# A change to a kernel

A Trainium2 kernel in raw Bass. Each change is traced through the code before it is run; then its result is given, and at the end why.

## The inputs

From the reference program:

~~~python
kernel_name = 'mk_gnn_preln_d4_gnn_r8_c2b613'
~~~

The reference program's inputs, by name, type and shape:

~~~text
x: float32 [1250, 512]
src: int32 [20000]
dst: int32 [20000]
edge_type_2: int32 [20000]
edge_weight: float32 [20000]
node_vec: float32 [1250]
L0_gnn_basis1: float32 [30, 512, 512]
L0_gnn_att1: float32 [2, 30]
L0_gnn_gate_w1: float32 [2, 512, 1]
L0_gnn_root1: float32 [512, 512]
L0_gnn_bias1: float32 [512]
L0_gnn_basis2: float32 [30, 512, 512]
L0_gnn_att2: float32 [2, 30]
L0_gnn_gate_w2: float32 [2, 512, 1]
L0_gnn_root2: float32 [512, 512]
L0_gnn_bias2: float32 [512]
L1_gnn_W0_1: float32 [512, 512]
L1_gnn_W1_1: float32 [512, 512]
L1_gnn_b1: float32 [512]
L1_gnn_W0_2: float32 [512, 512]
L1_gnn_W1_2: float32 [512, 512]
L1_gnn_b2: float32 [512]
L2_gnn_Ws_self: float32 [3, 512, 512]
L2_gnn_Ws_neigh: float32 [3, 512, 512]
L2_gnn_bs: float32 [3, 512]
L3_gnn_W: float32 [4, 512, 128]
L3_gnn_a: float32 [4, 256]
~~~

## The kernel

This version passes the check below. Parts that the changes do not touch are left out, as marked.

~~~python
from contextlib import ExitStack
import numpy as np
import concourse.bass as bass
from concourse import mybir
F32 = mybir.dt.float32
F32R = mybir.dt.float32r
BF16 = mybir.dt.bfloat16
I32 = mybir.dt.int32
U8 = mybir.dt.uint8
ALU = mybir.AluOpType
ACT = mybir.ActivationFunctionType
AX = mybir.AxisListType
NODES, H, EDGES, HEADS, LAT = 1250, 512, 20000, 4, 128
P = 125
NT = NODES // P
# ... lines 16 to 22 left out
PW = 2 * P
# ... lines 24 to 29 left out
BASES = 30
# ... lines 31 to 34 left out
SLOPE = 0.2
RGCN0, RGCN1, CONV0, CONV1, SAGE0, SAGE1, SAGE2, GAT = range(8)
# ... lines 37 to 45 left out
def z_before(l):
    return NT * sum(rels(m) for m in range(l))
def layer_of_z(q):
    return next(l for l in range(GAT + 1) if q < z_before(l + 1))
def splits_before(l):
    return NT * sum(rels(m) for m in range(l) if not is_conv(m))
def rest_tiles_before(l):
    return NT * sum(not is_conv(m) for m in range(l))
def rest_before(l):
    return NT * sum(rels(m) for m in range(l) if not is_conv(m))
def loads_before(l):
    return sum(7 if m == RGCN0 else 4 if m in (RGCN1, GAT) else 3 for m in range(l))
# ... lines 58 to 66 left out
def build(nc, a, out):
    ctx = ExitStack()
    with ctx:
        def sb(name, shape, dt=F32):
            return ctx.enter_context(nc.sbuf_tensor(name, shape, dt))
        def sem(name):
            return ctx.enter_context(nc.semaphore(name))
# ... lines 74 to 81 left out
        x_d = scratch("x_resid", [3, NODES, H], F32)
        hin_d = scratch("conv_in", [NODES, H], F32)
        rows_d = scratch("gat_rows", [8, NODES], F32)
        Z_AT, T_AT, SELF_AT, WTS_AT, WORK_AT, SUM_AT, RING_AT, HT_AT, BIAS_AT, END = (
            0, 20480, 26736, 31856, 38000, 41072, 45168, 50168, 51168, 52192)
        arena_at = -(-nc.sbuf_base // 32) * 32
        arena = sb("arena", [128, END])
# ... lines 89 to 92 left out
        wts_flat = arena[:, WTS_AT:WTS_AT + 3 * KT * H]
# ... lines 94 to 99 left out
        bias = arena[:, BIAS_AT:BIAS_AT + 2 * H].rearrange("p (n f) -> p n f", n=2)
# ... lines 101 to 104 left out
        rest_slab = nc.alloc_sbuf_tensor_at("rest_slab", [P, NODES], F32, offset=arena_at + 4 * (WTS_AT + KT * H))
# ... lines 106 to 149 left out
        raw_rows = arena[0:P, RING_AT + 2864:RING_AT + 2864 + 5 * PW].rearrange("p (v n c) -> p v n c", v=5, n=2)
        raw_count = arena[0:P, RING_AT + 4114:RING_AT + 4239].bitcast(BF16).rearrange("p (n c) -> p n c", n=2)
        raw_wbf = arena[0:P, RING_AT + 4240:RING_AT + 4320].bitcast(BF16)
        raw_wrest = arena[0:P, RING_AT + 4320:RING_AT + 4480]
        zfull = arena[:, 0:NT * H].rearrange("p (k f) -> p k f", k=NT)
        adjacency = arena[0:P, 5120:17620].rearrange("p (t n) -> p t n", t=NT)
        sums = arena[0:P, SUM_AT:SUM_AT + 6250].bitcast(BF16).rearrange("p (k n) -> p k n", k=NT)
        z_sage = rounded("z_sage", [128, 2, NT, H], 0)
        counts = rounded("counts", [128, NT, NODES], 10240)
        total = sums
        hh = arena[:, 0:NT * HEADS * (LAT + 1)].rearrange("p (t h f) -> p t h f", t=NT, h=HEADS)
# ... lines 161 to 172 stand in the diff
        prod = arena[:, T_AT + 3072:T_AT + 4096].rearrange("p (n f) -> p n f", n=2)
# ... lines 174 to 180 stand in the diff
        iota_c = sb("iota_c", [128, 128], BF16)
        table = sb("table", [128, 2, TILE_CHUNKS, 4])
        node_bf = sb("node_bf", [128, 2, NT // 2, 2, 4], BF16)
        coef_bf = sb("coef_bf", [128, 2, NT // 2, 5, 4], BF16)
        weight_rest = sb("weight_rest", [128, 2, NT // 2, 4])
        att = sb("att", [128, 2, 2 * BASES])
        gate_w = sb("gate_w", [128, 2, KT, 2])
        gates = sb("gates", [128, 2, 2])
        score_w = sb("score_w", [128, KT, 8])
        top = sb("top", [128, HEADS, NT])
        far = sb("far", [128, 1])
# ... lines 192 to 199 left out
        ps = ctx.enter_context(nc.psum_tensor("ps", [128, 8, 512], F32))
# ... lines 201 to 258 left out
        zact_mm = sem("zact_mm")
        zact_out = sem("zact_out")
# ... lines 261 to 266 left out
        x_stored = [sem(f"x_stored{n}") for n in range(2)]
# ... lines 268 to 280 left out
        score_row = sem("score_row")
        columns_ready = sem("columns_ready")
        score_copied = sem("score_copied")
        adrow_mm = sem("adrow_mm")
        adrow_ready = sem("adrow_ready")
        headrow_mm = sem("headrow_mm")
        headrow_ready = sem("headrow_ready")
        masked = sem("masked")
        top_ready = sem("top_ready")
        top_transposed = sem("top_transposed")
        top_row = sem("top_row")
# ... lines 292 to 300 stand in the diff
        head_out = sem("head_out")
        stored = sem("stored")
        def basis2_buffer(n):
            n = n % 4 if n < SUMS_EARLY else n % 2
            return basis2_near[:, n] if n < 2 else basis2_far[:, n]
        def hT_tile(g):
            l, t = divmod(g, NT)
            if l == RGCN1:
                return wts_flat[:, KT * P * t:KT * P * (t + 1)].rearrange("p (k c) -> p k c", k=KT) if t < 8 else hT[:, t - 8]
            if l == GAT:
                at = 22740 + KT * P * t if t < 7 else 47322 + KT * P * (t - 7)
                return arena[:, at:at + KT * P].rearrange("p (k c) -> p k c", k=KT)
            return hT[:, g % 2]
# ... lines 314 to 323 stand in the diff
            return eng.value_load(overflow[0:1, 0:1], min_val=0, max_val=1)
        def rows(ap2d, t):
            return ap2d[t * P:(t + 1) * P, :]
        def agg_before(l):
            return NT * l
        def wait_tiles(eng, n):
            if n <= NT * GAT:
                eng.wait_ge(zvec_mm, n)
            else:
                eng.wait_ge(zact_mm, z_before(GAT) + n - NT * GAT)
        def wait_z_empty(eng, q):
            l = layer_of_z(q)
            if is_conv(l) or l == GAT:
                eng.wait_ge(zact_out, q + 1)
            else:
                eng.wait_ge(split_done, splits_before(l) + q - z_before(l) + 1)
        MOST_ROWS = 120
        @block.sync
        def _(sp):
# ... lines 343 to 347 left out
            def load_basis2(n):
                b, kh = divmod(n, 2)
# ... lines 350 to 354 left out
            for n in range(NBAS):
                kh, m = divmod(n, BASES)
                j, q = divmod(m, 2)
# ... lines 358 to 383 left out
            def load_rests(l):
                wait_tiles(sp, NT * (l + 1))
                for n in range(NT * rels(l)):
                    t, r = divmod(n, rels(l))
# ... lines 388 to 403 left out
            sp.wait_ge(hin_stored, 16 * NT)
            for n in range(2):
                half = slice(5 * n, 5 * n + 5)
                move(adjacency[:, half].rearrange("p t n -> p (t n)"), weight_d[:, 25 * n:25 * n + 25, :].rearrange("p m c -> p (m c)"), adjacency_in)
            with sp.If(general != 0):
                sp.wait_ge(agg_mm, agg_before(SAGE0))
                for k in range(NT):
                    if k:
                        sp.wait_ge(degree_used, k)
                    sp.dma_start(rest_slab[:, :].rearrange("p (m c) -> p m c", c=PW), total_d[:, 5 * k:5 * k + 5, :]).then_inc(degree_in, 16)
                sp.wait_ge(degree_used, NT)
# ... lines 415 to 429 stand in the diff
                        sp.wait_ge(attn, i)
                    k = i % NT
                    sp.dma_start(total_row.rearrange("p (m c) -> p m c", c=PW), total_d[:, 5 * k:5 * k + 5, :]).then_inc(total_in, 16)
                    if i % NT == TOP_ROWS_AT + 3 and 1 <= i // NT < HEADS - 1:
                        load_head_rows(i // NT + 1)
                for h in range(HEADS):
                    store_head(h)
            with sp.Else():
                store_head(0)
                load_head_rows(2)
                store_head(1)
                load_head_rows(3)
                store_head(2)
                store_head(3)
            sp.wait_ge(stored, 32 * HEADS)
        @block.gpsimd
        def _(pool):
            pool.dma_start(att[:, 0, :], a["L0_gnn_att1"].rearrange("r b -> (r b)").partition_broadcast(128)).then_inc(att_in, 16)
            pool.dma_start(att[:, 1, :], a["L0_gnn_att2"].rearrange("r b -> (r b)").partition_broadcast(128)).then_inc(att_in, 16)
            pool.memset(ident[:, :], 0.0).then_inc(pool_step, 1)
            pool.memset(tri, 1.0).then_inc(pool_step, 1)
            pool.memset(ones_f, 1.0).then_inc(const_ready, 1)
            pool.memset(eps[:, :], LN_EPS).then_inc(const_ready, 1)
            pool.memset(far[:, :], FAR).then_inc(const_ready, 1)
            pool.iota(iota_c[:, :], [[1, 128]], base=0, channel_multiplier=0,
                      allow_small_or_imprecise_dtypes=True).then_inc(const_ready, 1)
# ... lines 456 to 459 left out
            pool.affine_select(out=ident[:, :], in_=ident[:, :], compare_op=ALU.not_equal, fill=1.0,
                               base=0, pattern=[[-1, 128]], channel_multiplier=1).then_inc(pool_step, 1)
            pool.wait_ge(pool_step, 4)
            pool.tensor_tensor(ident_pair, ident[:, 0:64], ident[:, 64:128], ALU.add).then_inc(const_ready, 1)
# ... lines 464 to 466 left out
            def load_layer(l):
                if l == RGCN0:
# ... lines 469 to 474 left out
                    pool.dma_start(bias[:, 0], a["L0_gnn_bias1"].partition_broadcast(128)).then_inc(weights_in, 16)
                elif l == RGCN1:
                    pool.dma_start(wts[:, 2], a["L0_gnn_root2"].rearrange("(p k) f -> p k f", p=128)).then_inc(weights_in, 16)
                    pool.dma_start(bias[:, 1], a["L0_gnn_bias2"].partition_broadcast(128)).then_inc(weights_in, 16)
# ... lines 479 to 481 left out
                elif is_conv(l):
# ... lines 483 to 485 left out
                    pool.dma_start(bias[:, l % 2], a["L1_gnn_b" + s].partition_broadcast(128)).then_inc(weights_in, 16)
                elif is_sage(l):
                    pool.dma_start(wts[:, 0], a["L2_gnn_Ws_neigh"][l - SAGE0].rearrange("(k p) f -> p k f", p=128)).then_inc(weights_in, 16)
                    pool.dma_start(wts[:, 2], a["L2_gnn_Ws_self"][l - SAGE0].rearrange("(k p) f -> p k f", p=128)).then_inc(weights_in, 16)
                    pool.dma_start(bias[:, l % 2], a["L2_gnn_bs"][l - SAGE0].partition_broadcast(128)).then_inc(weights_in, 16)
                else:
                    for hd in range(HEADS):
                        pool.dma_start(wts[:, 0, :, hd * LAT:(hd + 1) * LAT],
                                       a["L3_gnn_W"][hd].rearrange("(k p) f -> p k f", p=128)).then_inc(weights_in, 16)
            def load_x(q, src):
                if q == 0:
                    pool.wait_ge(basis2_used, NBAS)
                if q >= 2:
                    pool.wait_ge(x_ready, q - 1)
                    pool.wait_ge(x_stored[q % 2], 16 * ((q - 2) // 2 + 1))
                pool.dma_start(xin[0:P, q % 2], src).then_inc(x_in[q % 2], 16)
            load_layer(RGCN0)
            with nc.allow_non_contiguous_dma(reason="one scale per node"):
# ... lines 504 to 520 left out
            for l in LAYERS:
                wait_tiles(pool, NT * (l + 1))
                load_layer(l + 1)
                if l == CONV0:
                    pool.wait_ge(typed_summed, NT)
                    for hd in range(HEADS):
                        pool.dma_start(gat_w[:, :, hd * LAT:(hd + 1) * LAT],
                                       a["L3_gnn_W"][hd].rearrange("(k p) f -> p k f", p=128)).then_inc(a_in, 16)
                    for v in range(2):
                        pool.dma_start(a_both[:, v].rearrange("p (h f) -> p h f", h=HEADS),
                                       a["L3_gnn_a"][:, (1 - v) * LAT:(2 - v) * LAT].partition_broadcast(128)).then_inc(a_in, 16)
                if l in (RGCN1, CONV1, SAGE2):
                    blk = (RGCN1, CONV1, SAGE2).index(l)
                    if blk:
                        for n in range(2):
                            pool.wait_ge(x_stored[n], 16 * 5 * blk)
# ... lines 537 to 542 left out
                    for t in range(NT):
                        q = NT * blk + t
                        pool.wait_ge(x_ready, q + 1)
                        pool.dma_start(rows(x_d[blk], t), xin[0:P, q % 2]).then_inc(x_stored[q % 2], 16)
# ... lines 547 to 556 left out
            pool.wait_ge(x_stored[0], 16 * 15)
            pool.wait_ge(x_stored[1], 16 * 15)
            pool.wait_ge(transposed, NT * (GAT + 1))
            pool.dma_start(selfs[0:P], x_d[2].rearrange("(t p) f -> p t f", p=P)).then_inc(x3_in, 16)
            pool.wait_ge(agg_mm, agg_before(GAT))
            pool.memset(hh[:, :, :, LAT:LAT + 1], 1.0).then_inc(gat_in, 1)
        @block.tensor
        def _(pe):
# ... lines 565 to 568 left out
            def turn_fields():
                pe.wait_ge(fields_ready, 1)
                for n in range(2):
                    for v in range(4):
                        last = pe.transpose(ps[0:P, 4 + n, v * RP:(v + 1) * RP], fields[:, v, n * HALF:(n + 1) * HALF], ident[0:RP, 0:RP])
# ... lines 574 to 580 left out
            def turn_places():
                pe.wait_ge(places_ready, 1)
                pe.wait_ge(rec_ready, 1)
                for n in range(2):
                    last = pe.transpose(ps[0:P, 4 + n, 4 * RP:5 * RP], fields[:, 4, n * HALF:(n + 1) * HALF], ident[0:RP, 0:RP])
# ... lines 586 to 603 left out
            for n in range(NBAS):
                kh, m = divmod(n, BASES)
                j, q = divmod(m, 2)
# ... lines 607 to 629 left out
            def transpose_tile(l, t):
# ... lines 631 to 636 left out
                for k in range(KT):
                    last = pe.transpose(ps[:, g % 2, k * P:(k + 1) * P], h_all[0:P, t, k * 128:(k + 1) * 128], ident[0:P, 0:P])
# ... lines 639 to 653 left out
            def z_product(l, t, r=0, ks=range(KT)):
                q = z_before(l) + rels(l) * t + r
                w = w2 if l == RGCN1 else wts
                last = product(z_bank(q), l, t, lambda k: w[:, r, k, :], ks)
                if ks[-1] == KT - 1:
                    last.then_inc(zact_mm, 1)
# ... lines 660 to 683 left out
            def aggregate_tile(l, t):
# ... lines 685 to 694 left out
                elif is_rgcn(l):
# ... lines 696 to 771 left out
            def node_scores(t):
                g = NT * GAT + t
# ... lines 774 to 780 left out
            for l in LAYERS[2:]:
# ... lines 782 to 789 left out
                if is_conv(l):
                    pe.wait_ge(zact_out, z_before(l + 1))
# ... lines 792 to 796 left out
                for t in range(NT):
                    aggregate_tile(l, t)
                    if l == SAGE2 and t:
                        transpose_tile(GAT, t - 1)
                    if l == SAGE2 and t > 1:
                        node_scores(t - 2)
            transpose_tile(GAT, NT - 1)
            node_scores(NT - 2)
            node_scores(NT - 1)
            pe.wait_ge(score_row, 2)
            for t in range(NT):
                last = pe.transpose(ps[0:P, 3, 8 * t:8 * t + 8], score_rows[:, t * P:(t + 1) * P], ident[0:8, 0:8])
            last.then_inc(columns_ready, 1)
            def spread_scores(h):
                if h >= 2:
                    pe.wait_ge(adrow_ready, h - 1)
                for c in range(3):
                    nodes = slice(512 * c, min(512 * c + 512, NODES))
# ... lines 815 to 830 stand in the diff
            spread_scores(1)
            pe.wait_ge(score_copied, 1)
            pe.wait_ge(weights_in, 16 * loads_before(GAT + 1))
            for t in range(NT):
                z_product(GAT, t)
                if t == 1:
# ... lines 837 to 862 stand in the diff
                                         start=(k == 0 and t % 3 == 0), stop=(k == NT - 1), skip_group_check=True)
                    last.then_inc(attn_used, 1)
        @block.scalar
        def _(act):
            x_rows = a["x"].rearrange("(t p) f -> p t f", p=P)
            act.dma_start(first_x[0:MOST_ROWS], x_rows[0:MOST_ROWS]).then_inc(first_x_in, 16)
            act.dma_start(first_x[MOST_ROWS:P], x_rows[MOST_ROWS:P]).then_inc(first_x_in, 16)
            act.wait_ge(const_ready, 7)
            act.wait_ge(att_in, 32)
            for b in range(2):
                half = slice(64 * b, 64 * b + 64)
                last = act.activation(att_pair[half], att[half, 0, :].rearrange("p (r j b) -> p j r b", r=2, b=2)[:, :, :, b], ACT.Copy)
                last.then_inc(pairs_ready, 1)
            act.wait_ge(pairs_ready, 2)
            def gather_fields():
                act.wait_ge(fields_turned, 1)
                act.wait_ge(table_clear, 16)
                for n in range(2):
                    last = act.activation(rec.rearrange("p (c n) f -> p n f c", n=2)[:, n], ps[0:P, 4 + n, 0:4 * RP].rearrange("p (f c) -> p f c", f=4), ACT.Copy)
                last.then_inc(rec_ready, 1)
            def std(q):
                act.wait_ge(var_ready, q + 1)
                act.activation(mv[0:P, 2:3], mv[0:P, 1:2], ACT.Sqrt, bias=eps[0:P, :]).then_inc(std_ready, 1)
# ... lines 886 to 889 left out
            def empty_pair(m):
                qd, qp = divmod(m, NT // 2)
# ... lines 892 to 895 left out
                act.activation(typed[0:P, qd, :, PW * qp:PW * (qp + 1)].rearrange("p r (b c) -> p b r c", b=2),
                               both[:, :, PW:2 * PW].rearrange("p b (r c) -> p b r c", r=2), ACT.Copy)
                act.activation(stage_c[:, m % 3], both[:, :, 0:P], ACT.Copy)
                act.activation(stage_w[:, m % 3], both[:, :, P:PW], ACT.Copy).then_inc(pair_act, 1)
                if m:
                    store_pair(m - 1)
            for d in range(BASES):
# ... lines 903 to 906 left out
                if d == 18:
                    act.wait_ge(basis_used, BASES)
                    for q in range(2):
                        for r in range(2):
                            last = act.activation(wts[0:64, r, 2 * q:2 * q + 2], ps[64 * r:64 * r + 64, 2 * q:2 * q + 2, :], ACT.Copy)
                        last.then_inc(combined_act, 1)
                if d == 14:
                    act.wait_ge(first_var, 1)
                    act.activation(first_mv[:, :, 2], first_mv[:, :, 1], ACT.Sqrt, bias=eps[0:P, :]).then_inc(first_std, 1)
                if d >= 25 and d % 2 == 1:
                    empty_pair((d - 25) // 2)
                for r in range(2):
                    last = act.activation(diag[:, d % 4, 64 * r:64 * r + 64], ident_pair, ACT.Copy,
                                          scale=att_pair[:, d % (BASES // 2), r:r + 1])
# ... lines 921 to 923 left out
            for q in range(2):
                act.activation(wts[64:128, 0, 2 * q:2 * q + 2], ps[0:64, 4 - 4 * q:6 - 4 * q, :], ACT.Copy).then_inc(combined_act, 1)
            def copy_hT(l, t):
                g = NT * l + t
                act.wait_ge(transposed, g + 1)
                if g >= 2 and l not in (RGCN1, GAT):
                    wait_tiles(act, g - 1)
                act.activation(hT_tile(g).rearrange("p k c -> p (k c)"), ps[:, g % 2, 0:KT * P], ACT.Copy).then_inc(hT_ready, 1)
# ... lines 932 to 938 left out
            def high_part(l, t, r=0):
                q = z_before(l) + rels(l) * t + r
                act.wait_ge(zact_mm, q + 1)
                bank = ps[0:P, z_at(l, q), :]
                if is_rgcn(l):
                    act.activation(z_rel[0:P, t, r, 0, :], bank, ACT.Copy, scale=gates[0:P, (NT * l + t) % 2, r:r + 1]).then_inc(zact_out, 1)
                elif is_sage(l):
                    act.activation(z_sage[0:P, 0, t, :], bank, ACT.Copy).then_inc(zact_out, 1)
                elif is_conv(l):
                    act.activation(zfull[0:P, t, :], bank, ACT.Copy).then_inc(zact_out, 1)
                else:
                    act.activation(hh[0:P, t, :, 0:LAT], bank.rearrange("p (h f) -> p h f", h=HEADS), ACT.Copy).then_inc(zact_out, 1)
            def widen(g):
# ... lines 952 to 954 left out
                act.activation(wide[0:P, g % 2], typed[0:P, :, :, t * P:(t + 1) * P], ACT.Copy).then_inc(widened, 1)
# ... lines 956 to 1005 left out
            def copy_scores(n):
                act.wait_ge(score_mm, (8, NT)[n])
                if n == 0:
                    act.activation(score_rows[:, 0:8 * P].rearrange("p (n c) -> p n c", n=2), ps[0:8, 2:4, 0:4 * P], ACT.Copy).then_inc(score_row, 1)
                else:
                    act.activation(score_rows[:, 8 * P:NODES], ps[0:8, 4, 0:2 * P], ACT.Copy).then_inc(score_row, 1)
            for t in range(NT):
                std(2 * NT + t)
                if t:
                    copy_hT(GAT, t - 1)
                act.wait_ge(agg_mm, agg_before(SAGE2) + t + 1)
                act.activation(counts[0:P, t, :], counts[0:P, t, :].bitcast(F32), ACT.Relu, bias=far[0:P, :], scale=-FAR).then_inc(masked, 1)
            copy_scores(0)
            copy_hT(GAT, NT - 1)
            copy_scores(1)
# ... lines 1021 to 1032 stand in the diff
                high_part(GAT, t)
                if t == 1:
# ... lines 1035 to 1070 stand in the diff
            def step(ins):
                steps[0] += 1
                ins.then_inc(dve_step, 1)
                dve.wait_ge(dve_step, steps[0])
            dve.wait_ge(const_ready, 7)
            dve.wait_ge(edge_in, 64)
            step(dve.tensor_copy(sd, raw[:, 0:2].rearrange("p v c -> p (v c)").bitcast(I32)))
            step(dve.tensor_scalar(quo, sd, float(P), None, ALU.is_ge))
            for k in range(2, NT):
                step(dve.scalar_tensor_tensor(quo, sd, float(k * P), quo, ALU.is_ge, ALU.add))
            qs, qd = quo[:, 0:RC], quo[:, RC:2 * RC]
            dve.tensor_scalar(first_diag, ident[0:RP, 0:RP], qd[:, 0:1], None, ALU.mult).then_inc(firsts_ready, 1)
            dve.scalar_tensor_tensor(fields[:, 0:2].rearrange("p v c -> p (v c)"), quo, -float(P), sd, ALU.mult, ALU.add)
            dve.tensor_scalar(fields[:, 2, :], raw[:, 2, :].bitcast(I32), 0, None, ALU.not_equal)
            dve.tensor_copy(fields[:, 3, :], raw[:, 3, :]).then_inc(fields_ready, 1)
            dve.scalar_tensor_tensor(bucket, qd, float(NT), qs, ALU.mult, ALU.add)
            dve.memset(same_dst[:, :, 0:1], 0.0)
            dve.tensor_tensor(same_dst[:, :, 1:RC], qd[:, 1:RC].unsqueeze(1).broadcast_to([RP, NT, RC - 1]),
                              qd[:, 0:RC - 1].unsqueeze(1).broadcast_to([RP, NT, RC - 1]), ALU.is_equal)
            step(dve.tensor_tensor(tile_hot, qs.unsqueeze(1).broadcast_to([RP, NT, RC]),
                                   iota_c[0:RP, 0:NT].unsqueeze(2).broadcast_to([RP, NT, RC]), ALU.is_equal))
            hot_row, same_row, running_row = (v.rearrange("p k c -> p (k c)") for v in (tile_hot, same_dst, running))
            step(dve.tensor_tensor_scan(running_row, same_row, hot_row, 0.0, ALU.mult, ALU.add))
# ... lines 1094 to 1096 left out
            dve.scalar_tensor_tensor(later_tile, ps[0:RP, 6, 0:RP], qd[:, RC - 1:RC], tri[0:RP, 0:RP], ALU.is_lt, ALU.mult)
            dve.scalar_tensor_tensor(same_tile, ps[0:RP, 6, 0:RP], qd[:, RC - 1:RC], tri[0:RP, 0:RP], ALU.is_equal, ALU.mult).then_inc(tails_ready, 1)
            step(dve.scalar_tensor_tensor(lag, qd[:, 0:1], -8.0, part[0:RP, :], ALU.mult, ALU.add))
# ... lines 1100 to 1104 left out
            step(dve.tensor_tensor(tile_hot[:, :, 0], ps[0:RP, 6, 128:128 + NT], starts, ALU.add))
            step(dve.tensor_tensor_scan(running_row, same_row, hot_row, 0.0, ALU.mult, ALU.add))
            step(dve.tensor_copy(tile_hot[:, :, 0], starts))
            step(dve.tensor_tensor(running, running, tile_hot, ALU.mult))
            step(dve.tensor_reduce(rank, running.rearrange("p k c -> p c k"), AX.X, ALU.add))
            step(dve.tensor_scalar(drops, rank, MOST + 0.5, None, ALU.is_ge))
            dve.tensor_reduce(faults[:, 2:3], drops, AX.X, ALU.max).then_inc(faults_ready, 1)
            step(dve.tensor_scalar(high, rank, 128.5, -float(128 * CHUNKS - 1), ALU.is_ge, ALU.mult))
            step(dve.scalar_tensor_tensor(high, bucket, 2.0, high, ALU.mult, ALU.add))
            step(dve.tensor_scalar(rank, rank, -1.0, float(CHUNKS), ALU.add, ALU.mult))
            step(dve.tensor_tensor(rank, rank, high, ALU.add))
            dve.wait_ge(faults_summed, 1)
            step(dve.tensor_reduce(skipped, ps[:, 6, 256:260], AX.X, ALU.add))
            dve.tensor_scalar(overflow[:, :], skipped, 0.5, None, ALU.is_ge).then_inc(overflow_ready, 1)
            step(dve.tensor_scalar(skipped, skipped, float(SLOTS), None, ALU.mult))
            dve.tensor_scalar(fields[:, 4, :], rank, skipped[0:RP], None, ALU.add).then_inc(places_ready, 1)
            def norm_relu(q, xt, ht):
# ... lines 1122 to 1125 left out
                step(dve.tensor_scalar(ht, xt, mv[0:P, 0:1], mv[0:P, 3:4], ALU.subtract, ALU.mult))
                dve.tensor_scalar(ht, ht, 0.0, None, ALU.max).then_inc(h_ready, 1)
            def sum_basis2(n):
                b, kh = divmod(n, 2)
# ... lines 1130 to 1133 left out
                for r in range(2):
                    w = w2[:, r, 2 * kh:2 * kh + 2, :]
                    coef = att[:, 1, r * BASES + b:r * BASES + b + 1]
                    if b == 0:
                        last = dve.tensor_scalar(w, half, coef, None, ALU.mult)
                    else:
                        last = dve.scalar_tensor_tensor(w, half, coef, w, ALU.mult, ALU.add)
# ... lines 1141 to 1152 left out
            for t in range(NT):
                last = dve.tensor_scalar(first_x[0:P, t], first_x[0:P, t], first_mv[:, t, 0:1], first_mv[:, t, 3:4], ALU.subtract, ALU.mult)
# ... lines 1155 to 1164 left out
            dve.tensor_copy(iota2, iota_c[:, :].unsqueeze(2).broadcast_to([128, 128, 2]))
            def split_edges(u):
# ... lines 1167 to 1172 left out
                dve.tensor_scalar(coef[:, :, 3, :], edges[:, :, :, 2], -1.0, 1.0, ALU.mult, ALU.add)
                step(dve.tensor_copy(coef[:, :, 0, :], edges[:, :, :, 3]))
                step(dve.tensor_tensor(weight_rest[:, n], edges[:, :, :, 3], coef[:, :, 0, :], ALU.subtract))
                dve.engine_nop().then_inc(table_used, 1)
                step(dve.tensor_copy(coef[:, :, 1, :], weight_rest[:, n]))
                step(dve.tensor_tensor(coef[:, :, 2, :], weight_rest[:, n], coef[:, :, 1, :], ALU.subtract))
            def heat(m):
                u, i = divmod(m, NT // 2)
# ... lines 1181 to 1183 left out
                def spread(values, n):
                    return values.unsqueeze(2).broadcast_to([128, n, 128, 2])
                def each(v0, v1):
                    return hot[:, v0:v1].rearrange("p v b c j -> p (v b) c j")
                def again(v, n):
                    return hot[:, v].rearrange("p b c j -> p (b c j)").unsqueeze(1).broadcast_to([128, n, 512])
                if m >= 2:
                    dve.wait_ge(hot_used, m - 1)
                dve.tensor_tensor(each(0, 2), iota2.unsqueeze(1).broadcast_to([128, 4, 128, 2]), spread(nodes, 4), ALU.is_equal).then_inc(nodes_hot, 1)
                dve.wait_ge(nodes_hot, m + 1)
                dve.tensor_tensor(each(2, 5), again(1, 3), spread(coefs[:, 0:6], 6), ALU.mult)
                dve.tensor_tensor(each(5, 7), again(0, 2), spread(coefs[:, 6:10], 4), ALU.mult).then_inc(hot_ready, 1)
            def low_part(l, t, r=0):
                q = z_before(l) + rels(l) * t + r
                dve.wait_ge(zact_out, q + 1)
                bank = ps[0:P, 2 + q % 2, :]
                if is_rgcn(l):
                    ins = dve.scalar_tensor_tensor(z_rel[0:P, t, r, 1, :], bank, gates[0:P, (NT * l + t) % 2, r:r + 1],
                                                   z_rel[0:P, t, r, 0, :], ALU.mult, ALU.subtract)
# ... lines 1203 to 1205 left out
            def self_term(l, t):
# ... lines 1207 to 1209 left out
                if is_conv(l):
                    dve.scalar_tensor_tensor(selfs[0:P, t], bank, node_scale[0:P, t:t + 1], bias[0:P, l % 2, :],
                                             ALU.mult, ALU.add).then_inc(zvec_out, 1)
                else:
                    dve.tensor_tensor(selfs[0:P, t], bank, bias[0:P, l % 2, :], ALU.add).then_inc(zvec_out, 1)
# ... lines 1215 to 1245 left out
            def all_edges():
# ... lines 1247 to 1256 left out
                first(dve.tensor_scalar(tile_base, iota_c[0:P, 0:NT], float(P), None, ALU.mult))
# ... lines 1258 to 1264 left out
                dve.engine_nop().then_inc(chunk_hot, 1)
                dve.engine_nop().then_inc(chunk_used, 1)
                dve.engine_nop().then_inc(raw_pair, 1)
                with dve.Fori(0, NT) as qd:
                    with dve.Fori(0, NT // 2) as qp:
# ... lines 1270 to 1275 left out
                        for bb in range(2):
# ... lines 1277 to 1279 left out
                            with dve.Fori(0, EC) as c:
# ... lines 1281 to 1285 left out
                                for s in range(3):
                                    dve.tensor_scalar(onehots[0:P, 0, 2 + s, :], iota_c[0:P, :], dst, raw_w[:, s, bass.ds(c, 1)], ALU.is_equal, ALU.mult)
                                dve.tensor_scalar(onehots[0:P, 0, 5, :], iota_c[0:P, :], dst, raw_type[:, 1, bass.ds(c, 1)], ALU.is_equal, ALU.mult)
                                dve.tensor_scalar(onehots[0:P, 1, 0, :], iota_c[0:P, :], dst, raw_type[:, 0, bass.ds(c, 1)], ALU.is_equal, ALU.mult).then_inc(chunk_hot, 1)
# ... lines 1290 to 1292 left out
                        for v in range(3):
                            if v < 2:
                                near = typed[0:P, bass.ds(qd, 1), v, :].rearrange("p o n -> p (o n)")[:, bass.ds(qp * PW, PW)].rearrange("p (n c) -> p n c", n=2)
                                mark(dve.tensor_scalar(near, blk(v), float(MOST), None, ALU.min))
                            else:
                                near = raw_count
                                mark(dve.tensor_copy(near, blk(v)))
                            wait_marks()
                            mark(dve.tensor_tensor(raw_rows[:, (3, 4, 2)[v]], blk(v), near, ALU.subtract))
                        mark(dve.tensor_copy(raw_rows[:, 1], blk(0)))
                        wait_marks()
                        dve.tensor_tensor(raw_rows[:, 1], raw_rows[:, 1], blk(1), ALU.add)
# ... lines 1305 to 1309 left out
            def epilogue(l, t):
# ... lines 1311 to 1314 left out
                if is_sage(l):
                    ins = dve.scalar_tensor_tensor(tmp, bank, inv_deg[0:P, t:t + 1], selfs[0:P, t], ALU.mult, ALU.add)
                else:
                    ins = dve.tensor_tensor(tmp, bank, selfs[0:P, t], ALU.add)
# ... lines 1319 to 1330 left out
                if l == CONV1:
                    dve.wait_ge(hin_in[t % 2], 16 * (t // 2 + 1))
                    step(dve.scalar_tensor_tensor(tmp, tmp, 0.0, hin[0:P, t % 2], ALU.max, ALU.add))
                    step(dve.scalar_tensor_tensor(x, tmp, 0.5, x, ALU.mult, ALU.add))
                else:
                    step(dve.tensor_tensor(x, x, tmp, ALU.add))
                norm_relu(q, x, h_all[0:P, t])
                dve.engine_nop().then_inc(x_ready, 1)
            def add_rests(l):
                if is_conv(l):
                    return
                with dve.If(general != 0):
                    for t in range(NT):
                        dve.wait_ge(rest_used, rest_before(l) + (t + 1) * rels(l))
                        if is_sage(l):
                            dve.scalar_tensor_tensor(selfs[0:P, t], ps[0:P, 6, :], inv_deg[0:P, t:t + 1], selfs[0:P, t], ALU.mult, ALU.add).then_inc(rest_out, 1)
                        else:
                            dve.tensor_tensor(selfs[0:P, t], ps[0:P, 6, :], selfs[0:P, t], ALU.add).then_inc(rest_out, 1)
# ... lines 1349 to 1357 left out
            dve.engine_nop().then_inc(w2_ready, 1)
# ... lines 1359 to 1365 left out
            def score_weights(n):
                v, kp = divmod(n, 2)
                if n == 0:
                    dve.wait_ge(a_in, 96)
                step(dve.tensor_tensor(prod, gat_w[:, 2 * kp:2 * kp + 2, :], a_both[:, v:v + 1, :].broadcast_to([128, 2, H]), ALU.mult))
                step(dve.tensor_reduce(score_w[:, 2 * kp:2 * kp + 2, 4 * v:4 * v + 4], prod.rearrange("p k (h f) -> p k h f", h=HEADS), AX.X, ALU.add))
                dve.engine_nop().then_inc(score_w_ready, 1)
            dve.wait_ge(node_in, 16)
            dve.wait_ge(hin_stored, 16 * NT)
            for l in LAYERS[2:]:
                dve.wait_ge(weights_in, 16 * loads_before(l + 1))
                for t in range(NT):
# ... lines 1378 to 1382 left out
                    if l == CONV0:
                        dve.tensor_tensor_reduce(sums[:, t, :], typed[0:P, t, 0, :], typed[0:P, t, 1, :],
                                                 1.0, 0.0, ALU.add, ALU.add, inv_deg[0:P, t:t + 1]).then_inc(typed_summed, 1)
                if l == SAGE0:
                    with dve.If(general != 0):
                        for k in range(NT):
                            dve.wait_ge(degree_in, 16 * (k + 1))
                            dve.tensor_reduce(inv_deg[0:P, k:k + 1], rest_slab[:, :], AX.X, ALU.add).then_inc(degree_used, 1)
                        dve.wait_ge(degree_used, NT)
                    step(dve.tensor_scalar(inv_deg[0:P, :], inv_deg[0:P, :], 1.0, None, ALU.max))
                    step(dve.reciprocal(inv_deg[0:P, :], inv_deg[0:P, :]))
                add_rests(l)
                for t in range(NT):
                    epilogue(l, t)
# ... lines 1397 to 1403 stand in the diff
                                              1.0, NEG, ALU.subtract, ALU.max, top[0:P, h, t:t + 1]))
            def finish_tops(h):
                src = score[0:P, :, 4 + h]
                step(dve.tensor_tensor(top[0:P, h], top[0:P, h], src, ALU.add))
                step(dve.scalar_tensor_tensor(top[0:P, h], top[0:P, h], SLOPE, top[0:P, h], ALU.mult, ALU.max))
                dve.tensor_tensor(score2[0:P, h, 0], top[0:P, h], src, ALU.subtract)
                dve.scalar_tensor_tensor(score2[0:P, h, 1], src, -SLOPE, top[0:P, h], ALU.mult, ALU.add).then_inc(top_ready, 1)
            dve.wait_ge(masked, NT)
            for h in range(HEADS - 1):
                dve.wait_ge(adrow_ready, h + 1)
                for t in range(NT):
# ... lines 1415 to 1455 stand in the diff
                        finish_tops(HEADS - 1)
                finish_head(HEADS - 1)
            steps_before = steps[0]
            with dve.If(general == 0):
                attention(lambda i: total[:, i % NT, :], lambda i: None)
            with dve.Else():
                steps[0] = steps_before
                attention(lambda i: total_row, lambda i: dve.wait_ge(total_in, 16 * (i + 1)))
_INS = ["x", "src", "dst", "edge_type_2", "edge_weight", "node_vec",
        "L0_gnn_basis1", "L0_gnn_att1", "L0_gnn_gate_w1", "L0_gnn_root1", "L0_gnn_bias1",
        "L0_gnn_basis2", "L0_gnn_att2", "L0_gnn_gate_w2", "L0_gnn_root2", "L0_gnn_bias2",
        "L1_gnn_W0_1", "L1_gnn_W1_1", "L1_gnn_b1", "L1_gnn_W0_2", "L1_gnn_W1_2", "L1_gnn_b2",
        "L2_gnn_Ws_self", "L2_gnn_Ws_neigh", "L2_gnn_bs", "L3_gnn_W", "L3_gnn_a"]
def kernel(**inputs):
# ... lines 1470 to 1477 left out
    out = nc.dram_tensor("out_x", (NODES, H), F32, kind="ExternalOutput").ap()
# ... lines 1479 to 1481 left out
~~~

## The check

Each version is built for the chip and then run in the instruction-level simulator with its race detector on. The run must end, and the outputs must be finite and agree with the reference within bounds. A version can fail by a data race, a semaphore race, a deadlock, NaN or inf, wrong values, a read of memory that it has not written, or a refusal by the build. The simulator fills memory that was never written with NaN and refuses most reads of bytes that still belong to an earlier tile.

## Change 1, to the kernel above

~~~diff
--- before.py
+++ after.py
@@ -161,12 +161,11 @@
         ad_rows = nc.alloc_sbuf_tensor_at("ad_rows", [128, HEADS, NODES], F32, offset=arena_at + 4 * 5160)
         max_t = nc.alloc_sbuf_tensor_at("max_t", [P, NT, P], F32, offset=arena_at + 4 * HT_AT)
         attn_t = arena[:, 5160:7660].rearrange("p (n c) -> p n c", n=2)
-        neg_t = [arena[:, WTS_AT:WTS_AT + NODES], arena[:, 7660:7660 + NODES]]
+        scaled = arena[0:P, WTS_AT:WTS_AT + NT * LAT].rearrange("p (t f) -> p t f", t=NT)
         pos_t = arena[:, 22740:22740 + 3 * NODES].rearrange("p (n c) -> p n c", n=3)
         head_rows = [[arena[:, at:at + NODES] for at in pair] for pair in ((33904, 35154), (36404, WORK_AT))]
         score_rows = arena[0:8, 48822:48822 + NODES]
         top_rows = arena[0:2 * NT, 51418:51418 + 2 * P].rearrange("p (n c) -> p n c", n=2)
-        neg_vec = arena[0:P, 47322:47322 + NODES]
         total_row = arena[0:P, SUM_AT:SUM_AT + NODES]
         gat_w = arena[:, T_AT:T_AT + KT * H].rearrange("p (k f) -> p k f", k=KT)
         a_both = arena[:, T_AT + 2048:T_AT + 3072].rearrange("p (v f) -> p v f", v=2)
@@ -174,7 +173,7 @@
         small = work_flat[:, 2048:3072]
         rden = small[:, 64:64 + NT]
         minus_slope_dst = small[:, 128:128 + 4 * NT].rearrange("p (t v) -> p t v", v=4)
-        minus_dst = small[:, 192:192 + 4 * NT].rearrange("p (t v) -> p t v", v=4)
+        minus_rest_dst = small[:, 192:192 + 4 * NT].rearrange("p (t v) -> p t v", v=4)
         score = small[:, 256:256 + 8 * NT].rearrange("p (t v) -> p t v", v=8)
         score2 = small[:, 512:512 + 8 * NT].rearrange("p (h v t) -> p h v t", h=HEADS, v=2)
         ident = sb("ident", [128, 128])
@@ -292,9 +291,10 @@
         rows_stored = sem("rows_stored")
         headrow_in = sem("headrow_in")
         x3_in = sem("x3_in")
-        pos_ready = sem("pos_ready")
-        neg_ready = sem("neg_ready")
         below = sem("below")
+        above_zero = sem("above_zero")
+        shares_ready = sem("shares_ready")
+        head_scaled = sem("head_scaled")
         expd = sem("expd")
         attn = sem("attn")
         attn_used = sem("attn_used")
@@ -314,10 +314,8 @@
         def z_at(l, q):
             return (3 if l == GAT else 2) + q % 2
         TOP_ROWS_AT = 3
-        def vector_neg(i):
-            return i >= (HEADS - 2) * NT and i % 2 == 1
         def top_bank(h):
-            return 3 if h in (1, 2) else 7
+            return 3 if h == 2 else 7
         block = ctx.enter_context(nc.Block())
         def overflowed(eng):
             eng.wait_ge(overflow_ready, 1)
@@ -415,15 +413,20 @@
                 for l in (SAGE0, SAGE1, SAGE2):
                     load_rests(l)
             def load_head_rows(h):
-                sp.wait_ge(top_row, h - 1)
+                if h == 1:
+                    for n in range(2):
+                        sp.wait_ge(x_stored[n], 16 * 15)
+                sp.wait_ge(top_row, h)
                 sp.dma_start(rows_d.rearrange("(v h) (t c) -> h v t c", v=2, t=NT)[h], top_rows[:, h % 2, :]).then_inc(rows_stored, 16)
-                sp.wait_ge(rows_stored, 16 * (h - 1))
-                sp.wait_ge(expd, NT * (h - 1))
+                sp.wait_ge(rows_stored, 16 * h)
+                if h >= 2:
+                    sp.wait_ge(below, NT * (h - 1))
                 for v in range(2):
                     sp.dma_start(head_rows[h % 2][v], rows_d[4 * v + h].partition_broadcast(128)).then_inc(headrow_in, 16)
             def store_head(h):
                 sp.wait_ge(head_out, h + 1)
                 move(out.rearrange("(t p) f -> p t f", p=P)[:, :, h * LAT:(h + 1) * LAT], selfs[:, :, h * LAT:(h + 1) * LAT], stored)
+            load_head_rows(1)
             with sp.If(general != 0):
                 for i in range(HEADS * NT):
                     if i >= 1:
@@ -815,16 +818,18 @@
                     last = pe.matmul(ps[:, 5 * (1 - h % 2) + c, 0:nodes.stop - nodes.start], lhsT=ident[0:8, h:h + 1].broadcast_to([8, 128]),
                                      rhs=score_rows[:, nodes], start=True, stop=True)
                 last.then_inc(adrow_mm, 1)
-            def spread_tops(h):
-                pe.wait_ge(top_ready, h + 1)
+            def spread_tops():
+                pe.wait_ge(top_ready, 1)
                 for v in range(2):
                     pe.wait_ge(adrow_ready, 3 + v)
-                    if h:
-                        pe.wait_ge(headrow_ready, v + 1)
                     for t in range(NT):
-                        last = pe.matmul(ps[:, 5 * (1 - v) + t // 4, (t % 4) * P:(t % 4 + 1) * P], lhsT=score2[0:P, h, v, t:t + 1].broadcast_to([P, 128]),
+                        last = pe.matmul(ps[:, 5 * (1 - v) + t // 4, (t % 4) * P:(t % 4 + 1) * P], lhsT=score2[0:P, 0, v, t:t + 1].broadcast_to([P, 128]),
                                          rhs=ident[0:P, 0:P], start=True, stop=True)
                     last.then_inc(headrow_mm, 1)
+            def transpose_tops(h):
+                pe.wait_ge(top_ready, h + 1)
+                pe.transpose(ps[0:2 * NT, top_bank(h), 256:256 + P], score2[0:P, h].rearrange("p v t -> p (v t)"),
+                             ident[0:P, 0:P]).then_inc(top_transposed, 1)
             pe.wait_ge(agg_out, agg_before(GAT))
             pe.wait_ge(hT_ready, NT * (GAT + 1))
             spread_scores(0)
@@ -837,26 +842,23 @@
                     spread_scores(2)
                 if t == 3:
                     spread_scores(3)
-                if t == 6:
-                    spread_tops(0)
-            spread_tops(1)
-            def transpose_tops(h):
-                pe.wait_ge(top_ready, h + 1)
-                pe.transpose(ps[0:2 * NT, top_bank(h), 256:256 + P], score2[0:P, h].rearrange("p v t -> p (v t)"),
-                             ident[0:P, 0:P]).then_inc(top_transposed, 1)
+                if t == 5:
+                    spread_tops()
+            pe.wait_ge(headrow_ready, 1)
+            transpose_tops(1)
             pe.wait_ge(zact_out, z_before(GAT + 1))
-            pe.wait_ge(headrow_ready, 4)
+            pe.wait_ge(headrow_ready, 2)
             pe.wait_ge(gat_in, 1)
             for h in range(HEADS):
-                if h >= 2:
-                    pe.wait_ge(top_row, h - 1)
+                if h:
+                    pe.wait_ge(top_row, h)
                 for k in range(NT):
                     if k == TOP_ROWS_AT and 1 <= h < HEADS - 1:
-                        pe.wait_ge(head_out, h)
+                        pe.wait_ge(head_scaled, h)
                         transpose_tops(h + 1)
                     pe.wait_ge(attn, h * NT + k + 1)
                     if k == 0 and h >= 2:
-                        pe.wait_ge(head_out, h - 1)
+                        pe.wait_ge(head_scaled, h - 1)
                     for t in range(NT):
                         last = pe.matmul(ps[0:P, 4 * (h % 2) + t // 3, (t % 3) * (LAT + 1):(t % 3 + 1) * (LAT + 1)],
                                          lhsT=attn_t[0:P, (h * NT + k) % 2, t * P:(t + 1) * P], rhs=hh[0:P, k, h, :],
@@ -1021,12 +1023,12 @@
             def copy_ad_row(h):
                 act.wait_ge(adrow_mm, h + 1)
                 act.activation(ad_rows[:, h, :], ps[:, 5 * (1 - h % 2):5 * (1 - h % 2) + 3, :].rearrange("p n c -> p (n c)")[:, 0:NODES], ACT.Copy).then_inc(adrow_ready, 1)
-            def copy_head_rows(h):
+            def copy_head_rows():
                 for v in range(2):
-                    act.wait_ge(headrow_mm, 2 * h + v + 1)
+                    act.wait_ge(headrow_mm, v + 1)
                     b0 = 5 * (1 - v)
-                    act.activation(head_rows[h][v][:, 0:8 * P].rearrange("p (n c) -> p n c", n=2), ps[:, b0:b0 + 2, 0:4 * P], ACT.Copy)
-                    act.activation(head_rows[h][v][:, 8 * P:NODES], ps[:, b0 + 2, 0:2 * P], ACT.Copy).then_inc(headrow_ready, 1)
+                    act.activation(head_rows[0][v][:, 0:8 * P].rearrange("p (n c) -> p n c", n=2), ps[:, b0:b0 + 2, 0:4 * P], ACT.Copy)
+                    act.activation(head_rows[0][v][:, 8 * P:NODES], ps[:, b0 + 2, 0:2 * P], ACT.Copy).then_inc(headrow_ready, 1)
             copy_ad_row(0)
             copy_ad_row(1)
             for t in range(NT):
@@ -1035,36 +1037,34 @@
                     copy_ad_row(2)
                 if t == 3:
                     copy_ad_row(3)
-                if t == 6:
-                    copy_head_rows(0)
-            for n in range(2):
-                act.wait_ge(x_stored[n], 16 * 15)
-            copy_head_rows(1)
+                if t == 5:
+                    copy_head_rows()
             def copy_top_rows(h):
-                act.wait_ge(top_transposed, h - 1)
+                act.wait_ge(top_transposed, h)
+                if h == 3:
+                    act.wait_ge(rows_stored, 16)
                 act.activation(top_rows[:, h % 2, :], ps[0:2 * NT, top_bank(h), 256:256 + P], ACT.Copy).then_inc(top_row, 1)
-            def below_pos(i):
+            def scale_head(h, t):
+                if t == 0:
+                    act.wait_ge(shares_ready, h + 1)
+                    if h:
+                        act.wait_ge(head_out, h)
+                c0 = (t % 3) * (LAT + 1)
+                last = act.activation(scaled[:, t, :], ps[0:P, 4 * (h % 2) + t // 3, c0:c0 + LAT], ACT.Copy, scale=rden[0:P, t:t + 1])
+                if t == NT - 1:
+                    last.then_inc(head_scaled, 1)
+            copy_top_rows(1)
+            for i in range(HEADS * NT):
                 h, k = divmod(i, NT)
-                if k == 0 and h < 2:
-                    act.wait_ge(headrow_ready, 2 * h + 2)
-                elif k == 0:
-                    act.wait_ge(headrow_in, 32 * (h - 1))
-                if i == 1:
-                    act.wait_ge(top_ready, 3)
-                if i >= 3:
-                    act.wait_ge(attn, i - 2)
-                if not vector_neg(i):
-                    act.activation(neg_t[i % 2][0:P], head_rows[h % 2][1][0:P], ACT.Relu, bias=minus_slope_dst[0:P, k, h:h + 1])
-                act.activation(pos_t[0:P, i % 3], head_rows[h % 2][0][0:P], ACT.Relu, bias=minus_dst[0:P, k, h:h + 1]).then_inc(pos_ready, 1)
-            below_pos(0)
-            below_pos(1)
-            for i in range(HEADS * NT):
                 act.wait_ge(below, i + 1)
+                act.activation(pos_t[0:P, i % 3], pos_t[0:P, i % 3], ACT.Relu, bias=minus_slope_dst[0:P, k, h:h + 1]).then_inc(above_zero, 1)
+                act.wait_ge(above_zero, i + 1)
                 act.activation(pos_t[0:P, i % 3], pos_t[0:P, i % 3], ACT.Exp, scale=-1.0).then_inc(expd, 1)
-                if i + 2 < HEADS * NT:
-                    below_pos(i + 2)
-                if i % NT == TOP_ROWS_AT and 1 <= i // NT < HEADS - 1:
-                    copy_top_rows(i // NT + 1)
+                if k == TOP_ROWS_AT + 3 and 1 <= h < HEADS - 1:
+                    copy_top_rows(h + 1)
+                if h and 1 < k <= 6:
+                    scale_head(h - 1, 2 * (k - 2))
+                    scale_head(h - 1, 2 * (k - 2) + 1)
         @block.vector
         def _(dve):
             steps = [0]
@@ -1397,7 +1397,7 @@
             dve.wait_ge(columns_ready, 1)
             step(dve.tensor_copy(score[0:P].rearrange("p t v -> p (t v)"), ps[0:P, 3, 0:8 * NT]))
             dve.engine_nop().then_inc(score_copied, 1)
-            dve.tensor_scalar(minus_dst[0:P], score[0:P, :, 0:4], -1.0, None, ALU.mult)
+            dve.tensor_scalar(minus_rest_dst[0:P], score[0:P, :, 0:4], SLOPE - 1.0, None, ALU.mult)
             dve.tensor_scalar(minus_slope_dst[0:P], score[0:P, :, 0:4], -SLOPE, None, ALU.mult)
             def tile_top(h, t):
                 step(dve.tensor_tensor_reduce(max_t[:, :, :], ad_rows[0:P, h, :].rearrange("p (k c) -> p k c", k=NT), counts[0:P, :, t * P:(t + 1) * P].bitcast(F32),
@@ -1415,41 +1415,55 @@
                     tile_top(h, t)
                 finish_tops(h)
             dve.wait_ge(adrow_ready, HEADS)
-            def finish_head(h):
+            def head_shares(h):
                 dve.wait_ge(attn_used, NT * (h + 1))
+                if h:
+                    dve.wait_ge(head_scaled, h)
                 b0 = 4 * (h % 2)
                 den = ps[0:P, b0:b0 + 3, 0:3 * (LAT + 1)].rearrange("p n (c f) -> p n c f", c=3)[:, :, :, LAT]
                 step(dve.tensor_scalar(rden[0:P, 0:9].rearrange("p (n c) -> p n c", n=3), den, 1e-30, None, ALU.max))
                 step(dve.tensor_scalar(rden[0:P, 9:10], ps[0:P, b0 + 3, LAT:LAT + 1], 1e-30, None, ALU.max))
                 step(dve.reciprocal(rden[0:P], rden[0:P]))
+                dve.engine_nop().then_inc(shares_ready, 1)
+            def add_head(h):
+                dve.wait_ge(head_scaled, h + 1)
+                x = selfs[0:P, :, h * LAT:(h + 1) * LAT]
+                dve.tensor_tensor(x, scaled, x, ALU.add).then_inc(head_out, 1)
+            def finish_head(h):
+                head_shares(h)
+                b0 = 4 * (h % 2)
                 for t in range(NT):
                     c0 = (t % 3) * (LAT + 1)
                     x = selfs[0:P, t, h * LAT:(h + 1) * LAT]
                     last = dve.scalar_tensor_tensor(x, ps[0:P, b0 + t // 3, c0:c0 + LAT], rden[0:P, t:t + 1], x, ALU.mult, ALU.add)
                 last.then_inc(head_out, 1)
             dve.wait_ge(x3_in, 16)
-            dve.wait_ge(zact_out, z_before(GAT + 1))
+            dve.wait_ge(headrow_ready, 2)
+            dve.wait_ge(zact_mm, z_before(GAT + 1))
             def smaller(i):
                 h, k = divmod(i, NT)
-                if vector_neg(i):
-                    dve.tensor_scalar(neg_vec, head_rows[h % 2][1][0:P], minus_slope_dst[0:P, k, h:h + 1], 0.0,
-                                      ALU.add, ALU.max).then_inc(neg_ready, 1)
-                    dve.wait_ge(neg_ready, sum(vector_neg(j) for j in range(i + 1)))
-                dve.wait_ge(pos_ready, i + 1)
-                neg = neg_vec if vector_neg(i) else neg_t[i % 2][0:P]
-                dve.tensor_tensor(pos_t[0:P, i % 3], pos_t[0:P, i % 3], neg, ALU.min).then_inc(below, 1)
+                if k == 0 and h:
+                    dve.wait_ge(headrow_in, 32 * h)
+                near, far_rows = (v[0:P] for v in head_rows[h % 2])
+                dve.scalar_tensor_tensor(pos_t[0:P, i % 3], near, minus_rest_dst[0:P, k, h:h + 1], far_rows, ALU.add, ALU.min).then_inc(below, 1)
             def attention(count, ready):
                 smaller(0)
+                smaller(1)
                 for i in range(HEADS * NT):
-                    if i + 1 < HEADS * NT:
-                        smaller(i + 1)
+                    h, k = divmod(i, NT)
+                    if i + 2 < HEADS * NT:
+                        if i:
+                            dve.wait_ge(attn, i)
+                        smaller(i + 2)
                     dve.wait_ge(expd, i + 1)
                     if i >= 2:
                         dve.wait_ge(attn_used, i - 1)
                     ready(i)
                     dve.tensor_tensor(attn_t[0:P, i % 2], pos_t[0:P, i % 3], count(i), ALU.mult).then_inc(attn, 1)
-                    if i % NT == 1 and i > NT:
-                        finish_head(i // NT - 1)
+                    if h and k == 1:
+                        head_shares(h - 1)
+                    if h and k == 8:
+                        add_head(h - 1)
                     if i < 2 * NT and i % 2 == 0:
                         tile_top(HEADS - 1, i // 2)
                     if i == 2 * NT - 1:
~~~

### Trace

1. The hunks in order.
- Buffers: `neg_t` and `neg_vec` go. `scaled` is added at WTS_AT, 31856 to 33136. `minus_dst` becomes `minus_rest_dst`, in the same bytes.
- Semaphores: `pos_ready` and `neg_ready` go; `above_zero`, `shares_ready` and `head_scaled` come.
- `vector_neg` goes. `top_bank(h)` is 3 for h == 2 only, else 7, so `top_bank(1)` moves to 7.
- sync: `load_head_rows` now also serves head 1, with shifted counts, and waits on `below` instead of `expd`.
- tensor: `spread_tops` serves head 0 only, at t == 5. `transpose_tops(1)` is new, and the waits on `head_out` become waits on `head_scaled`.
- scalar: `below_pos` goes. The loop does Relu, Exp, `copy_top_rows` and the new `scale_head`.
- vector: `smaller` becomes one fused instruction, run two trips ahead. `finish_head` splits into `head_shares` and `add_head`, except for the last head.

2. Arithmetic. `smaller` forms min(near + (SLOPE-1)d, far). The Relu then adds -SLOPE·d, giving max(0, min(near - d, far - SLOPE·d)). The old value was the min of the two Relus, which is equal. Exp with scale -1 follows. The values hold.

3. Does the first write of `pos_t` (22740 to 26490) hit live bytes? The GAT `hT_tile` takes 22740 + 500t for t < 7, ending at 26240. Its readers are `node_scores` and `z_product`. The vector queue has `dve.wait_ge(zact_mm, z_before(GAT + 1))`, which the last product meets; the Trainium skill's TensorE page states that matmuls start and complete in program order. So the tiles are dead by then.

4. `scaled` covers `wts[:, 0]`, the GAT weights. Scalar writes it only after its own `high_part(GAT, 9)`, which waits for the last product. For later heads, `act.wait_ge(head_out, h)` puts the next head's writes after `add_head` has read it. Both directions are ordered.

5. Head 1 rows lie at 36404 and at WORK_AT, whose bytes held the residual tiles. The removed scalar wait on `x_stored` reappears in `load_head_rows(1)` as `sp.wait_ge(x_stored[n], 16 * 15)`. `smaller(10)` waits for `headrow_in` at 32, which is two DMAs of 16. The read is covered.

6. Bank 7 for `transpose_tops(1)`: `spread_tops` with v=0 wrote banks 5 to 7, and scalar's copy of them raises `headrow_ready` to 1. The line `pe.wait_ge(headrow_ready, 1)` stands before the transpose. Head 0's products go to banks 0 to 3. Head 1's products (banks 4 to 7) wait for `top_row` at 1, after the copy out. No two engines meet in that bank.

7. Start-up waits. `spread_tops` needs `top_ready` 1 and `adrow_ready` 3 and 4; scalar performs `copy_ad_row(3)` at t == 3, before its `copy_head_rows()` at t == 5. Then `transpose_tops(1)` raises `top_transposed` to 1, `copy_top_rows(1)` passes, and `top_row` is 1. Start-up runs through.

8. Ring of `pos_t`. Trip i=0 writes slot 2 with no wait, and it is free. Trip 1 issues `smaller(3)` into slot 0 after `attn` >= 1, when trip 0's product has been read out. Trip 14 issues `smaller(16)` into slot 1 after `attn` >= 14, meaning product 13 (slot 1) is done. The ring is safe, and `below` reaches 17 at trip 14.

9. Head 0's end. At i=11 vector runs `head_shares(0)`: it waits for `attn_used` 10, which tensor gives after k=9 of head 0, and raises `shares_ready` to 1. Scalar's pieces for head 0 run at h=1: k=2 does t=0,1; k=3 does 2,3; k=4 does 4,5; k=5 does 6,7; k=6 does 8,9. Only t == 9 carries `last.then_inc(head_scaled, 1)`, so `head_scaled` becomes 1 at i=16.

10. Tensor at h=1, k=3 (i=13): `pe.wait_ge(head_scaled, h)` needs 1, and only then does `transpose_tops(2)` raise `top_transposed` to 2. Can scalar get to i=16 while tensor stands here? Tensor has finished i=10 to 12, so `attn_used` is 13. Vector trip 14 needs `attn_used` >= 13 and passes, having issued `smaller(16)`. Trip 15 issues `smaller(17)` and then needs 14, and stops. `below` is 18, so scalar passes its `below` waits for i=15 and i=16 and reaches the tail of i=16.

11. Scalar's tail order at i=16 (h=1, k=6) is then the question. First comes `if k == TOP_ROWS_AT + 3 and 1 <= h < HEADS - 1: copy_top_rows(h + 1)`. With TOP_ROWS_AT = 3 the test is k == 6 and the call is `copy_top_rows(2)`, whose first line is `act.wait_ge(top_transposed, h)`, needing 2. Only after that, on the same queue, comes `scale_head(0, 8)` and `scale_head(0, 9)`.

12. The cycle: scalar waits for `top_transposed` 2; tensor gives it only after `head_scaled` 1; scalar gives that only after its present wait. Is there another source? The printed lines raise `top_transposed` only in `transpose_tops`, called for 1 before the head loop and for 2 at this blocked place. `head_scaled` is raised only in `scale_head` at t == NT - 1. Scalar handles its queue in order, strict FIFO on the Trainium skill's TensorE page, so the later `scale_head` cannot overtake the wait. Nothing breaks the cycle.

13. In the head phase the general branch changes only vector's and sync's code. The tensor and scalar loops stand outside any branch, so the cycle does not depend on the data. Vector is stuck at trip 15 on `attn_used` 14, and sync later on stores for heads that never finish.

14. Remaining places. `top_rows` slot 1 is reused at h=3 behind `rows_stored` 16. Bank 3 for `transpose_tops(2)` would have been free after `head_scaled` 1. `rden` is guarded by `dve.wait_ge(head_scaled, h)`. `attn_t` overwrites `ad_rows` for heads 0 and 1 on the same vector queue, after the top loops that read them, where `step` makes vector wait for each read. None of these adds a fault.

15. Weighing: no race or wrong value was found in the trips before i=13, and from there scalar and tensor wait on each other on every schedule. The forecast is a deadlock in head 1, with scalar at i=16 in `copy_top_rows(2)` and tensor at k=3 on `head_scaled`.

Verdict before the run: it deadlocks (chance of passing: 3 in 100).

### Result

The version deadlocked.

~~~text
DeadlockException: Deadlock detected!
simulate(): machine quiescent with 19 timeline(s) still parked — deadlock:
  core 0 I-11495: parked on SemWait { wait: SyncWait { sync_type: semaphore, id: 221, ant_name: Some("attn_used"), wait_mode: sem_ge_imm, wait_value: Some(14), wait_reg: None }, receive_overhead_ns: 7 }
  core 0 I-11998: parked on SemWait { wait: SyncWait { sync_type: semaphore, id: 96, ant_name: Some("barrier_Pool_Activation_PE_DVE_SP_gather"), wait_mode: sem_ge_imm, wait_value: Some(4), wait_reg: None }, receive_overhead_ns: 8 }
  core 0 I-656: parked on SemWait { wait: SyncWait { sync_type: semaphore, id: 222, ant_name: Some("head_out"), wait_mode: sem_ge_imm, wait_value: Some(1), wait_reg: None }, receive_overhead_ns: 0 }
  core 0 I-7450: parked on SemWait { wait: SyncWait { sync_type: semaphore, id: 218, ant_name: Some("head_scaled"), wait_mode: sem_ge_imm, wait_value: Some(1), wait_reg: None }, receive_overhead_ns: 12 }
  core 0 I-8993: parked on SemWait { wait: SyncWait { sync_type: semaphore, id: 210, ant_name: Some("top_transposed"), wait_mode: sem_ge_imm, wait_value: Some(2), wait_reg: None }, receive_overhead_ns: 8 }
[cut]
~~~

## Trying a fix

Steps 10 to 12 found it: tensor's `head_scaled` 1 against scalar's `top_transposed` 2; scaling must precede `copy_top_rows`. Sync's parked `head_out` 1 shows a hidden second cycle: trip 18's `smaller(20)` needs `load_head_rows(2)`, queued behind `store_head(0)`, yet `add_head(0)` follows. Heads 3 and 1 repeat it.

~~~diff
--- before.py
+++ after.py
@@ -439,8 +439,8 @@
                     store_head(h)
             with sp.Else():
+                load_head_rows(2)
                 store_head(0)
-                load_head_rows(2)
+                load_head_rows(3)
                 store_head(1)
-                load_head_rows(3)
                 store_head(2)
                 store_head(3)
@@ -1061,9 +1061,9 @@
                 act.wait_ge(above_zero, i + 1)
                 act.activation(pos_t[0:P, i % 3], pos_t[0:P, i % 3], ACT.Exp, scale=-1.0).then_inc(expd, 1)
-                if k == TOP_ROWS_AT + 3 and 1 <= h < HEADS - 1:
-                    copy_top_rows(h + 1)
                 if h and 1 < k <= 6:
                     scale_head(h - 1, 2 * (k - 2))
                     scale_head(h - 1, 2 * (k - 2) + 1)
+                if k == TOP_ROWS_AT + 3 and 1 <= h < HEADS - 1:
+                    copy_top_rows(h + 1)
         @block.vector
         def _(dve):
~~~

At i=16 scalar now raises `head_scaled` before it waits for `top_transposed`, so tensor can transpose; i=26 goes the same way. Sync loads the rows of heads 2 and 3 before the stores that wait for `add_head` at i=18 and i=28, so `smaller(20)` and `smaller(30)` are fed. Loads still wait for `below` 10 and 20, and no count changes. The remaining risk is a race in the code that the deadlock kept from running; it looks small. Chance of passing: 86 in 100.

The patched version passed the check.

The pass confirms that both reorderings together end the deadlock and let later trips finish without a reported race; neither hunk was run alone, and the patched version was not run on a chip. It cures the fault. The parked `head_out` 1 does not by itself show the second cycle: the first stops vector at trip 15, before `add_head(0)`, and so parks sync there too. The second cycle follows from the code.

## Why change 1 failed

The rule comes from the code and from the queue order of step 11: a wait cannot be met by an increment behind it on the same in-order queue, whether directly or through other queues. Before the change vector's `finish_head(0)` at trip 11 freed both tensor and sync's store, before scalar wanted head 2's rows in `below_pos(20)`, at the end of its trip 18. The skill lists unsatisfiable semaphore waits as a cause of hangs, so a chip would likely hang too.

The trace in hindsight. The forecast was right, and steps 9 to 12 decided it.

Step 14's "None of these adds a fault" holds for the places it lists, but its list leaves out sync's order of stores and loads. The waits for later head rows were traced only for head 1, in step 5. In the non-general branch, `smaller(20)` needs `headrow_in` 64, so the order of `store_head(0)` and `load_head_rows(2)` had to be traced too. The first cycle masked this second one. The patched version mends both at once, so no run shows the second cycle by itself.

The first result settles that the start-up of step 7 completes and that trip 15 is reached. It left later trips open; the pass of the patched version covers them.

To carry over. When work moves to another in-order queue, or to another place on its own, check for each wait on that queue whether the increment that frees it depends on work queued behind it, and repeat this for every queue that feeds it, stores and loads included, after one cycle is found.
